# A change to a kernel

A Trainium2 kernel in raw Bass. Each change is traced through the code before it is run; then its result is given, and at the end why.

## The inputs

From the reference program:

~~~python
kernel_name = 'mk_conv_seq_d1_conv_nhwc256_r2_3cfb64'
_drawn_inputs = setup_inputs
def setup_inputs(seed: int=0):
    np.random.seed(seed)
    _w = jnp.asarray
    def _rec_inputs():
        import jax
        import jax.numpy as jnp
        _gk = jax.random.key(seed)
        x = -0.0003929 + 0.9999 * jax.random.normal(jax.random.fold_in(_gk, 1), (16, 32, 32, 128), jnp.float32)
        return x
    x = _rec_inputs()
    def _L0_conv_setup():
        import math
        import jax, jax.numpy as jnp
        import numpy as np
        B, H, W, C = (16, 32, 32, 128)
        _POS = [(-1, -1), (-1, 0), (-1, 1), (0, -1), (0, 0), (0, 1), (1, -1), (1, 0), (1, 1)]
        def _local_attn(hn, w_qkv, b_qkv):
            Bb, Hh, Ww, Cc = hn.shape
            qkv = jnp.einsum('bhwc,dc->bhwd', hn, w_qkv) + b_qkv
            q, k, v = jnp.split(qkv, 3, axis=-1)
            kp = jnp.pad(k, ((0, 0), (1, 1), (1, 1), (0, 0)))
            vp = jnp.pad(v, ((0, 0), (1, 1), (1, 1), (0, 0)))
            scale = 1.0 / math.sqrt(Cc)
            scores = jnp.stack([(q * kp[:, 1 + dy:1 + dy + Hh, 1 + dx:1 + dx + Ww, :]).sum(-1) for dy, dx in _POS], axis=-1) * scale
            w = jax.nn.softmax(scores, axis=-1)
            out = jnp.zeros_like(v)
            for i, (dy, dx) in enumerate(_POS):
                out = out + w[..., i:i + 1] * vp[:, 1 + dy:1 + dy + Hh, 1 + dx:1 + dx + Ww, :]
            return out
        key = jax.random.key(seed)
        ks = jax.random.split(key, 6)
        return {'h': jax.random.normal(ks[0], (B, H, W, C), jnp.float32), 'w_perc': jax.random.normal(ks[1], (3 * C, 1, 3, 3), jnp.float32) * 0.1, 'b_perc': jnp.zeros((3 * C,), jnp.float32), 'w_up1': jax.random.normal(ks[2], (2 * C, 3 * C, 1, 1), jnp.float32) * 0.02, 'b_up1': jnp.zeros((2 * C,), jnp.float32), 'w_up2': jax.random.normal(ks[3], (C, 2 * C, 1, 1), jnp.float32) * 0.02, 'b_up2': jnp.zeros((C,), jnp.float32), 'w_qkv': jax.random.normal(ks[4], (3 * C, C), jnp.float32) * 0.02, 'b_qkv': jnp.zeros((3 * C,), jnp.float32)}
    _L0_conv_all = _L0_conv_setup()
    _L0_conv_in = {k: v for k, v in _L0_conv_all.items() if k in ('w_perc', 'b_perc', 'w_up1', 'b_up1', 'w_up2', 'b_up2', 'w_qkv', 'b_qkv')}
    del _L0_conv_all
    return {'x': x, 'L0_conv_w_perc': _L0_conv_in['w_perc'], 'L0_conv_b_perc': _L0_conv_in['b_perc'], 'L0_conv_w_up1': _L0_conv_in['w_up1'], 'L0_conv_b_up1': _L0_conv_in['b_up1'], 'L0_conv_w_up2': _L0_conv_in['w_up2'], 'L0_conv_b_up2': _L0_conv_in['b_up2'], 'L0_conv_w_qkv': _L0_conv_in['w_qkv'], 'L0_conv_b_qkv': _L0_conv_in['b_qkv']}
def setup_inputs(seed=0):
    import zlib
    import numpy as np
    out = dict(_drawn_inputs(seed))
    spreads = {'L0_conv_b_perc': (0.0, 0.8),
     'L0_conv_b_up1': (0.0, 0.524),
     'L0_conv_b_up2': (0.0, 0.1),
     'L0_conv_b_qkv': (0.0, 0.1)}
    factors = {'L0_conv_w_perc': 3.011, 'L0_conv_w_up1': 2.804}
    for name, (base, spread) in spreads.items():
        noise = np.random.default_rng([zlib.crc32(name.encode()), seed]).standard_normal(out[name].shape)
        drawn = base * np.exp(spread * noise) if base else spread * noise
        out[name] = jnp.asarray(drawn.astype(out[name].dtype))
    for name, factor in factors.items():
        out[name] = (out[name] * factor).astype(out[name].dtype)
    return out
~~~

## The kernel

This version passes the check below. Parts that the changes do not touch are left out, as marked.

~~~python
from contextlib import ExitStack
import numpy as np
import concourse.bass as bass
from concourse import mybir
from concourse.alu_op_type import AluOpType as ALU
ACT = mybir.ActivationFunctionType
AX = mybir.AxisListType
F32 = mybir.dt.float32
F32R = mybir.dt.float32r
BF16 = mybir.dt.bfloat16
P = 128
B, H, W, C = 16, 32, 32, 128
PIX = H * W
TR = P // W
T = H // TR
CH = 512
NCH = PIX // CH
HID = 2 * C
# ... lines 19 to 23 left out
VT = C + 1
# ... lines 25 to 27 left out
WIN = W // K4
S = H * WIN
NJ = 6
ROWW = WIN + 2
# ... lines 32 to 36 left out
def place(col):
    return col % K4 * WIN + col // K4
def window_masks(dtype):
    m = np.full((P, T // 2 + 1, KEYS), NEG, dtype)
    m[:, :, NEAR:] = 0.0
    for kind in range(T // 2 + 1):
        for qy in range(TR):
            for qx in range(W):
                for dk in range(3):
                    if (kind == 0 and qy + dk == 0) or (kind == T // 2 and qy + dk == TR + 1):
                        continue
                    for kx in range(max(0, qx - 1), min(W, qx + 2)):
                        m[qy * W + place(qx), kind, dk * W + place(kx)] = 0.0
    return m
def zero_keys():
    z = np.full((P, T, NZ), NEG, np.float32)
    for i in range(T):
        for q in range(P):
            qy, qx = i * TR + q // W, q % WIN * K4 + q % W // WIN
            rows = 3 - (qy == 0) - (qy == H - 1)
            cols = 3 - (qx == 0) - (qx == W - 1)
            z[q, i, 0:9 - rows * cols] = 0.0
    return z
def build(nc, x_planes, x_rows, w_perc, b_perc, w1_c, b_up1, w2_c, b_up2, wqk_c, wv_c, b_qkv, ident_bf_c,
          mask_c, zero_c, out):
    with ExitStack() as ctx:
        def sb(name, shape, dt=F32):
            return ctx.enter_context(nc.sbuf_tensor(name, shape, dt))
        def sem(name):
            return ctx.enter_context(nc.semaphore(name))
        def psum(name, banks):
            return ctx.enter_context(nc.psum_tensor(name, [P, banks, CH], F32))
# ... lines 69 to 71 left out
        ident_bf = sb("ident_bf", [P, P], BF16)
# ... lines 73 to 79 left out
        w1T = sb("w1T", [P, 3, HID])
# ... lines 81 to 91 left out
        wg = sb("wg", [P, 3, 3, 3])
# ... lines 93 to 95 left out
        xp = sb("xp", [P, 2, K4, H, ROWW])
# ... lines 97 to 103 left out
        m13 = sb("m13", [P, CH])
        ps_sb = sb("ps_sb", [P, CH])
        ru_sb = sb("ru_sb", [P, CH])
# ... lines 107 to 129 left out
        def o_of(i):
            return o_rows.get(i, o_sb) if isinstance(i, int) else o_sb
        def h_of(i, par):
            return h_last[:, :] if isinstance(i, int) and i == B - 1 else h_around[:, par, :]
        def v_of(i, par):
            return v_last[:, :, :] if isinstance(i, int) and i == B - 1 else v_sb[:, par, :, :]
        def by_row(a):
            return a.rearrange("p (d o) -> p d o", d=3)
        v_flat = v_sb[:, 0, :, :].rearrange("p t c -> p (t c)")
        y_flat = y[:, :, :, :].rearrange("p h k s -> p (h k s)")
        hid_flat = hid[:, :, :].rearrange("p h c -> p (h c)")
        m_flat, s_flat, work_flat = (a[:, :, :].rearrange("p b c -> p (b c)") for a in (m_ps, s_ps, work))
# ... lines 142 to 147 stand in the diff
        TAPS = (0, 2)
        w1_in = [sem(f"w1_in{m}") for m in range(3)]
        filters_in = sem("filters_in")
        ident_in = sem("ident_in")
        biases_in = sem("biases_in")
        weights_in = sem("weights_in")
        x_loaded = [sem(f"x_loaded{i}") for i in range(2)]
        xr_loaded = [sem(f"xr_loaded{i}") for i in range(2)]
        stored = [sem(f"stored{i}") for i in range(2)]
        zeroed = sem("zeroed")
        wt_ready = sem("wt_ready")
        wt_copied = sem("wt_copied")
        b1_ready = sem("b1_ready")
        b1_done = sem("b1_done")
        z_base_done = sem("z_base_done")
# ... lines 163 to 168 stand in the diff
        sums_done = sem("sums_done")
        weff_done = sem("weff_done")
        end0_done = sem("end0_done")
        whi_done = sem("whi_done")
        wlo_done = sem("wlo_done")
        wlo_dve_done = sem("wlo_dve_done")
        primed = sem("primed")
        bq_wide_done = sem("bq_wide_done")
        consts_done = sem("consts_done")
# ... lines 178 to 182 left out
        o_ready = sem("o_ready")
# ... lines 184 to 199 left out
        rsum_done = sem("rsum_done")
        ptc_done = sem("ptc_done")
        pt_done = sem("pt_done")
        pt_moved = sem("pt_moved")
        pt_dve_done = sem("pt_dve_done")
        pt_pool_done = sem("pt_pool_done")
        o_done = sem("o_done")
# ... lines 207 to 217 left out
        pn_done = sem("pn_done")
# ... lines 219 to 224 left out
        def p_blocks(row, tiles=range(T)):
            for dk in range(3):
                shift, near = divmod(row + dk - 1, TR)
                first, end = max(tiles[0], -shift), min(tiles[-1] + 1, T - shift)
                yield (slice(row * W, (row + 1) * W), slice(first, end), slice(dk * W, (dk + 1) * W),
                       slice(near * W, (near + 1) * W), slice(first + shift, end + shift),
                       slice((near + 2 - dk) * W, (near + 3 - dk) * W))
        def steady(eng, body, last):
# ... lines 233 to 241 left out
            last()
# ... lines 243 to 259 left out
        def is_image(n, i):
            return isinstance(n, int) and n == i
        def m_bank(n, half, b):
            if is_image(n, 0):
# ... lines 264 to 266 left out
        def m_count(n, half, b):
            return 2 * b + half + 1 if is_image(n, 0) else n * 6 + (3 * half + b + 1)
        def from_image(n, base):
            return not isinstance(n, int) or n >= base
        block = ctx.enter_context(nc.Block())
        @block.sync
        def _(sp):
            def load(dst, src, **kw):
                sp.dma_start(dst, src, **kw).then_inc(weights_in, 16)
            def load_planes(n, par):
                sp.dma_start(xp[:, par, :, :, :].rearrange("p k r w -> p (k r w)"), x_planes[n]).then_inc(
                    x_loaded[par], 16)
            def load_rows(n, par):
# ... lines 280 to 285 stand in the diff
            load(bqk[:, :], b_qkv[0:2 * C].rearrange("(j p) -> p j", p=P), allow_slow_non_contiguous=True)
            load(bv[:, :], b_qkv[2 * C:3 * C].partition_broadcast(P))
            sp.dma_start(bp[:, :], b_perc.rearrange("(c m) -> c m", m=3)).then_inc(biases_in, 16)
            sp.dma_start(b1[:, :], b_up1.rearrange("(h p) -> p h", p=P),
                         allow_slow_non_contiguous=True).then_inc(biases_in, 16)
            sp.dma_start(b2[:, :], b_up2.rearrange("(p a) -> p a", a=1)).then_inc(biases_in, 16)
            load(mask_bf[:, :, :], mask_c)
            load(zeros[:, :, :], zero_c)
            load_planes(1, 1)
            load_rows(0, 0)
            load_rows(1, 1)
            def store_out(n):
                for g in range(2):
                    sp.wait_ge(o_done, n * 2 - 5 + g)
                    sp.dma_start(out[n - 3][:, g * CH:(g + 1) * CH],
# ... lines 301 to 306 stand in the diff
                for a in range(2):
                    cols = slice(CH + a * CH // 2, CH + (a + 1) * CH // 2)
                    sp.wait_ge(o_done, B * 2 + a)
                    sp.dma_start(out[B - 1][:, cols], o_of(B - 1)[:, cols]).then_inc(stored[1], 16)
            def move_p(n, par):
                if isinstance(n, int) and n == 2:
                    sp.wait_ge(zeroed, 5)
                sp.wait_ge(ptc_done, n * 2 - 2)
                for row in range(TR):
                    for rows, there, cols, to_rows, to_there, to_cols in p_blocks(row):
                        sp.dma_start(pt[to_rows, par, to_there, to_cols], ptc[rows, there, cols]).then_inc(pt_moved, 16)
            def body(n, par, conv, attn, store, more):
                if conv and (not isinstance(n, int) or n + 2 < B):
                    sp.wait_ge(ab_done, n * 2 + 2)
                    sp.wait_ge(fcge_done, n * 3 + 3)
                    load_planes(n + 2, par)
# ... lines 323 to 327 left out
                if store and from_image(n, 3):
                    store_out(n)
            steady(sp, body, store_late)
            for g in range(2):
                sp.wait_ge(stored[g], 16 * (B + g))
        @block.tensor
        def _(pe):
            def keep_busy(count):
                for _ in range(count):
# ... lines 337 to 348 stand in the diff
            def small_weights():
                pe.wait_ge(weights_in, 16 * N_W)
                wq, wk = wqk_in[:, 0, :], wqk_in[:, 1, :]
                pe.matmul(work[:, 2, P:2 * P], wq, wk, start=True, stop=True)
                pe.matmul(work[:, 2, 2 * P:2 * P + 1], wq, bqk[:, 1:2], start=True, stop=True)
                pe.matmul(work[:, 2, 2 * P + 1:2 * P + 2], wk, bqk[:, 0:1], start=True, stop=True)
                pe.wait_ge(biases_in, 48)
                for g in range(2):
                    for m in range(3):
                        last = pe.matmul(work[:, 2, g:g + 1], w1T[:, m, g * P:(g + 1) * P], bp[:, m:m + 1],
                                         start=(m == 0), stop=(m == 2))
                last.then_inc(b1_ready, 1)
# ... lines 361 to 363 left out
                for _ in range(3):
                    last = pe.matmul(m_ps[:, 2, S:CH], w1T[:, 0, 0:P], w1T[:, 0, 0:S], start=True, stop=True)
                last.then_inc(warm_done, 1)
            def products(n, par, half, j):
                b, col = M_PLACE[j]
                bank = m_bank(n, half, b)
                steps = [(dy, a, c) for dy in (1, 0, 2) for a, c in ((whi, thi), (whi, tlo), (wlo, thi))]
                for s, (dy, a, c) in enumerate(steps):
                    first, end = max(0, (1 - dy) * WIN), min(S, S + (1 - dy) * WIN)
                    by = (dy - 1) * WIN
                    last = pe.matmul(bank[:, col + first:col + end], a[:, j, dy, half * P:(half + 1) * P],
                                     c[:, par, T_PLACE[j], first + by:end + by], start=(s == 0),
                                     stop=(s == len(steps) - 1), skip_group_check=True)
                return last
            def unit(n, par, i):
# ... lines 379 to 384 left out
                if col == 0 and half == 0 and is_image(n, 1):
# ... lines 386 to 388 left out
                last = products(n, par, half, j)
                if col:
                    last.then_inc(m_ready, 1)
            def first_image():
# ... lines 393 to 406 left out
                for j, k in ((3, 3), (2, 4), (4, 5)):
                    pe.wait_ge(wlo_dve_done, k)
                    for half in range(2):
                        last = products(0, 0, half, j)
                        if j != 2:
                            last.then_inc(m_ready, 1)
# ... lines 413 to 415 left out
            def up(n):
                def add(c, w, half, h, **kw):
                    return pe.matmul(up_bank(n, c), w[:, half * C:(half + 1) * C], h[:, half, c * CH:(c + 1) * CH], **kw)
# ... lines 419 to 422 left out
                if is_image(n, 2):
# ... lines 424 to 432 left out
                if is_image(n, 1):
# ... lines 434 to 438 left out
            def project_q(n, hp, c, b):
                cols = slice(W + c * CH, W + (c + 1) * CH)
                pe.matmul(work[:, b, :], wqk[:, :], h_of(n - 1, hp)[:, cols], start=True, stop=True).then_inc(q_ready, 1)
            def project_q_parts(n, c):
                if from_image(n, 2):
                    pe.wait_ge(rmax_done, n * 8 + (4 * c - 12))
                if from_image(n, 3):
                    pe.wait_ge(o_done, n * 2 + (c - 5))
                cols = slice(c * CH, (c + 1) * CH)
                pe.wait_ge(h_hi_done, n * 2 + (c - 1))
                pe.matmul(s_ps[:, c, :], wqk_hi[:, :], h_hi[:, cols], start=True, stop=False)
                pe.matmul(s_ps[:, c, :], wqk_lo[:, :], h_hi[:, cols], start=False, stop=False)
                pe.wait_ge(h_lo_done, n * 2 + (c - 1))
                pe.matmul(s_ps[:, c, :], wqk_hi[:, :], h_lo[:, cols], start=False, stop=True).then_inc(q_ready, 1)
            def project_v(n, hp, part):
                for u, i in enumerate(V_PARTS[part]):
                    last = pe.matmul(v_bank(n, part)[:, u * VT:(u + 1) * VT], h_of(n - 1, hp)[:, W + i * P:W + (i + 1) * P], wvT[:, :],
                                     start=True, stop=True)
                last.then_inc(v_ready, 1)
            def score(n, hp, g):
                s = s_bank(g)[:, :, 0:NEAR]
                for u in range(4):
                    for row in range(TR):
                        q = ((4 * g + u) * TR + row) * W
                        last = pe.matmul(s[row * W:(row + 1) * W, u, :], q_sb[:, q:q + W],
                                         h_of(n - 1, hp)[:, q:q + NEAR], start=True, stop=True,
                                         skip_group_check=True)
                last.then_inc(s_ready, 1)
            def values(n, hp, g):
# ... lines 468 to 474 left out
                for i, first, end in blocks:
                    above = i * TR - 1
                    last = pe.matmul(o_bank(n, g)[:, (first - g * half) * W:(end - g * half) * W], v_of(n - 3, hp)[:, i, :],
                                     pt[:, hp, i, (first - above) * W:(end - above) * W], start=(i == blocks[0][0]),
                                     stop=(i == blocks[-1][0]), skip_group_check=True)
                last.then_inc(o_ready, 1)
            def last_attention():
                n, hp = B, 1
                pe.wait_ge(hid_done, n * 2 - 1)
                for c in range(NCH):
                    pe.wait_ge((m13_done, ru_done)[c], n * 2)
                    pe.matmul(up_bank(n, c), w2T[:, 0:C], hid[:, 0, c * CH:(c + 1) * CH], start=True, stop=False)
# ... lines 487 to 489 left out
                for c in range(NCH):
                    pe.wait_ge(hid_done, n * 2 + c)
                    pe.matmul(up_bank(n, c), w2T[:, C:2 * C], hid[:, 1, c * CH:(c + 1) * CH], start=False,
# ... lines 493 to 497 left out
                pe.wait_ge(o_done, n * 2 - 5)
# ... lines 499 to 502 left out
                pe.wait_ge(o_done, n * 2 - 7)
# ... lines 504 to 507 left out
                pe.wait_ge(o_done, n * 2 - 6)
                score(n, hp, 1)
                project_v(n, hp, 2)
                values(n, 1, 1)
                pe.wait_ge(z_done, n * 4 - 2)
                pe.wait_ge(pt_done, 6)
                pe.wait_ge(pt_dve_done, 6)
                for g in range(2):
                    values(n + 1, 0, g)
                pe.wait_ge(v_done, n * 3)
                pe.wait_ge(z_done, n * 4)
# ... lines 519 to 527 stand in the diff
                    if conv:
                        for i in which:
                            unit(n, par, i)
                if is_image(n, 0):
                    middle_tap()
                    small_weights()
                    first_image()
                    return
                units(0, 1, 2, 3)
                if is_image(n, 1):
# ... lines 538 to 546 left out
                if is_image(n, 1):
# ... lines 548 to 556 left out
                        project_q_parts(n, c)
                    pe.wait_ge(h_done, n * 2)
                    for part in range(3):
                        project_v(n, 1 - par, part)
                    for g in range(2):
                        pe.wait_ge(q_done, n * 2 + (g - 1))
                        score(n, 1 - par, g)
                if not is_image(n, 1):
                    units(9, 10, 11)
            steady(pe, body, last_attention)
# ... lines 567 to 573 stand in the diff
                act.wait_ge(tp_done, n * 2 + 2)
                for part in T_PARTS:
                    nc.scalar.copy(thi[:, par, part, :], t[:, part, :]).then_inc(thi_done, 1)
            def take_m13(n, half):
                act.wait_ge(m_ready, m_count(n, half, 0))
                if half or from_image(n, 1):
                    act.wait_ge(ru_done, n * 2 + half)
                nc.scalar.copy(m13[:, :], m_bank(n, half, 0)).then_inc(m13_done, 1)
            def gelu(n, half):
                act.wait_ge(y_part_done, n * 8 + (4 * half + 4))
# ... lines 584 to 586 left out
                if is_image(n, 1) and half:
                    act.wait_ge(hlo_dve_done, 1)
                elif from_image(n, 1):
                    act.wait_ge(hlo_done, n * 2 + (half - 1))
                nc.scalar.activation(hid[:, half, :].rearrange("p (r k s) -> p k r s", k=K4, s=WIN),
                                     y[:, half, :, :].rearrange("p k (r s) -> p k r s", s=WIN), ACT.Gelu,
                                     bias=b1eff[:, half:half + 1]).then_inc(hid_done, 1)
            def high_hid(n, half):
                act.wait_ge(hid_done, n * 2 + (half + 1))
# ... lines 596 to 603 stand in the diff
                nc.scalar.activation(primer[:, :], w1T[:, 0, 0:1], ACT.Gelu).then_inc(primed, 1)
            def prime_exp():
                act.wait_ge(primed, B + 1)
                nc.scalar.activation(primer[:, :], w1T[:, 0, 0:1], ACT.Exp).then_inc(primed, 1)
            act.wait_ge(zeroed, 1)
# ... lines 609 to 617 stand in the diff
                                         scale=wg[:, m, dy, 1:2]).then_inc(diag_done, 1)
            act.wait_ge(acc_done, 6)
            nc.scalar.mul(whi[:, 0, :, :], tap0, -1.5).then_inc(whi_done, 1)
            nc.scalar.mul(end0, tap0, -1.5).then_inc(end0_done, 1)
            high_t(0, 0)
            def high_weights(k, j):
                act.wait_ge(weff_done, k)
                nc.scalar.copy(whi[:, j, :, :], weff[j]).then_inc(whi_done, 1)
            high_weights(1, 1)
            act.wait_ge(sums_done, 2)
            nc.scalar.mul(whi[:, 5, :, :], acc[2], -6.0).then_inc(whi_done, 1)
# ... lines 629 to 640 left out
            def place(hp, row, tiles=range(T)):
                for rows, there, cols, to_rows, to_there, to_cols in p_blocks(row, tiles):
                    nc.scalar.copy(pt[to_rows, hp, to_there, to_cols], ptc[rows, there, cols]).then_inc(pt_done, 1)
            def place_p(n, par, rows):
                act.wait_ge(ptc_done, n * 2 - 2)
                act.wait_ge(o_ready, n * 2 - 6)
                for row in rows:
                    place(par, row)
            def exp(n, i):
                act.wait_ge(rmax_done, n * 8 + (i - 7))
                nc.scalar.activation(p_sb[:, i, 0:KEYS], p_sb[:, i, 0:KEYS], ACT.Exp, bias=negmax[:, i:i + 1],
                                     scale=-1.0, accum_out=p_sum[:, i:i + 1]).then_inc(p_done, 1)
            def high_h(n, hp, c):
# ... lines 654 to 656 left out
                nc.scalar.copy(h_hi[:, c * CH:(c + 1) * CH],
                               h_of(n - 1, hp)[:, W + c * CH:W + (c + 1) * CH]).then_inc(h_hi_done, 1)
            def take_q(n, c):
                act.wait_ge(q_ready, n * 2 + (c - 1))
                sums = work[:, 0 if c == 0 else 2, :] if is_last(n) else s_ps[:, c, :]
                nc.scalar.activation(q_sb[:, c * CH:(c + 1) * CH], sums,
                                     ACT.Identity, bias=bq_s[:, :]).then_inc(q_done, 1)
            def last_gelu():
                half, rows = H // 2, S // 2
                for c in range(NCH):
# ... lines 667 to 670 left out
                    nc.scalar.activation(hid[:, 1, c * CH:(c + 1) * CH].rearrange("p (r k s) -> p k r s", k=K4, s=WIN),
                                         y[:, 1, :, c * rows:(c + 1) * rows].rearrange("p k (r s) -> p k r s", s=WIN),
                                         ACT.Gelu, bias=b1eff[:, 1:2]).then_inc(hid_done, 1)
            def last():
# ... lines 675 to 677 left out
                place_p(n, 0, (0,))
                take_q(n, 0)
                place(0, 1)
                take_q(n, 1)
                for i in range(T):
                    exp(n, i)
                for g in range(2):
                    act.wait_ge(ptc_done, n * 2 + (g - 1))
                    if g == 0:
# ... lines 687 to 692 stand in the diff
                    high_t(1, 1)
                    take_m13(0, 1)
                    gelu(0, 0)
                    high_hid(0, 0)
                    prime_gelu()
                    return
                if is_image(n, 1):
                    take_m13(1, 0)
                    gelu(0, 1)
# ... lines 702 to 719 left out
                if is_image(n, 2):
# ... lines 721 to 730 left out
                if is_image(n, 3):
# ... lines 732 to 771 left out
            steady(act, body, last)
        @block.vector
        def _(dve):
            dve.wait_ge(filters_in, 16)
            nc.vector.tensor_scalar(wg[:, :, :, :], wp[:, :, :, :], -1 / 6, None, ALU.mult).then_inc(filters_done, 1)
            dve.wait_ge(filters_done, 1)
            def rows(a):
                return a.rearrange("p (r w) -> p r w", w=WIN)
            def transform_ab(n, par):
                d1, d2, d3, d4 = (xp[:, par, k, :, 1:WIN + 1] for k in range(K4))
                dve.wait_ge(x_loaded[par], n * 8 + (8 if par else 16))
                if from_image(n, 1):
                    dve.wait_ge(tlo_done, n * 2)
                nc.vector.scalar_tensor_tensor(out=rows(ab[:, 0, :]), in0=d2, scalar=-4.0, in1=d4, op0=ALU.mult,
                                               op1=ALU.add).then_inc(ab_done, 1)
                nc.vector.scalar_tensor_tensor(out=rows(ab[:, 1, :]), in0=d1, scalar=-4.0, in1=d3, op0=ALU.mult,
# ... lines 788 to 799 left out
            def low_h(n, hp):
                for c in range(NCH):
                    cols = slice(c * CH, (c + 1) * CH)
# ... lines 803 to 805 left out
                    nc.vector.tensor_tensor(h_lo[:, cols], h_of(n - 1, hp)[:, W + c * CH:W + (c + 1) * CH],
                                            h_hi[:, cols].bitcast(F32), ALU.subtract).then_inc(h_lo_done, 1)
# ... lines 808 to 810 left out
                                        ALU.subtract).then_inc(hlo_dve_done, 1)
            def low_weights(j, k):
                dve.wait_ge(whi_done, k)
                nc.vector.tensor_tensor(wlo[:, j, :, :], weff[j], whi[:, j, :, :].bitcast(F32),
                                        ALU.subtract).then_inc(wlo_dve_done, 1)
            def low_end(j, tap, by, k):
                dve.wait_ge(whi_done, k)
                nc.vector.scalar_tensor_tensor(out=wlo[:, j, :, :], in0=tap, scalar=by,
                                               in1=whi[:, j, :, :].bitcast(F32), op0=ALU.mult,
                                               op1=ALU.subtract).then_inc(wlo_dve_done, 1)
# ... lines 821 to 829 stand in the diff
                        nc.vector.scalar_tensor_tensor(out=to[:, dy, :], in0=w1T[:, m, :],
                                                       scalar=wg[:, m, dy, i:i + 1], in1=acc[i][:, dy, :],
                                                       op0=ALU.mult, op1=ALU.add).then_inc(acc_done, 1)
                        if k == 1 and m == 2 and dy == 0:
                            transform_ab(0, 0)
# ... lines 835 to 841 stand in the diff
            nc.vector.tensor_tensor(weff[1], sum02, acc[1], ALU.add).then_inc(weff_done, 1)
            nc.vector.scalar_tensor_tensor(out=mix02, in0=tap0, scalar=0.25, in1=acc[2], op0=ALU.mult,
                                           op1=ALU.add).then_inc(sums_done, 1)
            low_weights(1, 2)
            low_end(5, acc[2], -6.0, 3)
            dve.wait_ge(biases_in, 48)
            dve.wait_ge(consts_done, 2)
            dve.wait_ge(wt_copied, 2)
            dve.wait_ge(wa_hi_done, 1)
            nc.vector.tensor_tensor(b1eff[:, :], work[:, 2, 0:2], b1[:, :], ALU.add).then_inc(b1_done, 1)
            dve.wait_ge(sums_done, 2)
            dve.wait_ge(warm_done, 1)
            nc.vector.scalar_tensor_tensor(out=weff[3], in0=acc[1], scalar=-0.5, in1=mix02, op0=ALU.mult,
                                           op1=ALU.subtract).then_inc(weff_done, 1)
            nc.vector.tensor_tensor(weff[2], sum02, acc[1], ALU.subtract).then_inc(weff_done, 1)
            low_weights(3, 4)
            dve.wait_ge(weff_done, 3)
            nc.vector.scalar_tensor_tensor(out=weff[4], in0=acc[1], scalar=0.5, in1=mix02, op0=ALU.mult,
# ... lines 860 to 865 left out
            def combine(n, half):
                i = half + 1
                dve.wait_ge(m13_done, n * 2 + i)
                dve.wait_ge(m_ready, m_count(n, half, 1))
                if half or from_image(n, 1):
                    dve.wait_ge(y_part_done, n * 8 + 4 * half)
                nc.vector.tensor_tensor(ps_sb[:, :], m13[:, :], m_bank(n, half, 1), ALU.add).then_inc(ps_done, 1)
                nc.vector.tensor_tensor(ru_sb[:, :], m13[:, :], m_bank(n, half, 1), ALU.subtract).then_inc(ru_done, 1)
            def combine_y(n, half):
# ... lines 875 to 877 left out
                p, s, r, u = ps_sb[:, 0:S], ps_sb[:, S:CH], ru_sb[:, 0:S], ru_sb[:, S:CH]
# ... lines 879 to 901 left out
            def add_zero_keys(n, g, parts=range(2)):
                s = s_bank(g)
                if from_image(n, 2):
                    dve.wait_ge(ptc_done, n * 2 + (g - 3))
                dve.wait_ge(s_ready, n * 2 + (g - 1))
                for part, first, end in (Z_PARTS[g][k] for k in parts):
                    tiles = V_PARTS[part][first:end]
                    z = v_bank(n, part)[:, 0:len(V_PARTS[part]) * VT].rearrange("p (t c) -> p t c", c=VT)[:, first:end, C:VT]
                    dve.wait_ge(v_ready, n * 3 + (part - 2))
                    nc.vector.tensor_tensor(s[:, tiles[0] - 4 * g:tiles[-1] + 1 - 4 * g, NEAR:KEYS],
                                            z.to_broadcast([P, len(tiles), NZ]), z_base[:, tiles[0]:tiles[-1] + 1, :],
                                            ALU.add).then_inc(z_done, 1)
            def tile_max(g, u):
                i = 4 * g + u
                nc.vector.tensor_tensor_reduce(out=p_sb[:, i, 0:KEYS], in0=s_bank(g)[:, u, 0:KEYS],
                                               in1=mask_bf[:, g + u, :], scale=-1.0, scalar=-NEG, op0=ALU.add,
                                               op1=ALU.min, accum_out=negmax[:, i:i + 1]).then_inc(rmax_done, 1)
            def row_max(n, hp, g, part):
                dve.wait_ge(z_done, n * 4 + (2 * g - 2))
                take_v(n, hp, part)
                for u in range(4):
                    tile_max(g, u)
# ... lines 924 to 931 left out
            def turn_p(n, g):
                dve.wait_ge(pn_done, n * 2 + (g - 1))
                if is_last(n):
                    dve.wait_ge(pt_done, 6)
                    dve.wait_ge(pt_dve_done, 6)
                elif from_image(n, 2):
                    dve.wait_ge(pt_moved, n * MOVED - MOVED)
                tiles = slice(4 * g, 4 * g + 4)
                nc.vector.transpose(ptc[:, tiles, :], p_sb[:, tiles, 0:NEAR]).then_inc(ptc_done, 1)
            def add_h(n, hp, g):
                cols = slice(g * CH, (g + 1) * CH)
                dve.wait_ge(o_ready, n * 2 + (g - 5))
                if from_image(n, 4) and not (isinstance(n, int) and n > B):
                    dve.wait_ge(stored[g], n * 16 - 48)
                nc.vector.tensor_tensor(o_of(n - 3)[:, cols], o_bank(n, g), h_of(n - 3, hp)[:, W + g * CH:W + (g + 1) * CH],
                                        ALU.add).then_inc(o_done, 1)
            def place(hp, row, tiles=range(T)):
                for rows, there, cols, to_rows, to_there, to_cols in p_blocks(row, tiles):
                    nc.vector.tensor_copy(pt[to_rows, hp, to_there, to_cols],
                                          ptc[rows, there, cols]).then_inc(pt_dve_done, 1)
            def finish_last_y():
# ... lines 953 to 955 left out
                for c in range(NCH):
                    rows = slice(c * S // 2, (c + 1) * S // 2)
                    y03 = y[:, 1, 0:4:3, rows]
                    nc.vector.tensor_tensor(y03, y03, sums[:, :, rows], ALU.add).then_inc(y_done, 1)
            def last():
                n, hp = B, 1
                sum_h(n, 0, (0,))
                add_h(n, 1, 0)
                sum_h(n, 0, (1,))
                dve.wait_ge(ptc_done, n * 2 - 2)
                dve.wait_ge(o_ready, n * 2 - 6)
                place(0, 3)
                take_v(n, hp, 0)
                place(0, 2)
                add_zero_keys(n, 0, (0,))
                last_row_max(0, 1, (0, 1, 2))
                add_zero_keys(n, 0, (1,))
                last_row_max(0, 2, (3,))
                take_v(n, hp, 1)
                add_zero_keys(n, 1, (0,))
                last_row_max(1, 3, (0, 1))
                sums(n, 0)
                add_zero_keys(n, 1, (1,))
                last_row_max(1, 4, (2, 3))
# ... lines 980 to 993 stand in the diff
            def add_both_h():
                n = B + 1
                dve.wait_ge(o_ready, n * 2 - 4)
                nc.vector.tensor_tensor(o_of(n - 3).rearrange("p (g c) -> p g c", g=2), m_ps[:, 1:3, :],
                                        h_of(n - 3, 0)[:, W:W + PIX].rearrange("p (g c) -> p g c", g=2),
                                        ALU.add).then_inc(o_done, 2)
            def add_last_h():
                n, hp = B + 2, 1
                dve.wait_ge(o_ready, n * 2 - 4)
                for a in range(2):
                    cols = slice(CH + a * CH // 2, CH + (a + 1) * CH // 2)
                    nc.vector.tensor_tensor(o_of(n - 3)[:, cols], o_bank(n, 1)[:, a * CH // 2:(a + 1) * CH // 2],
                                            h_of(n - 3, hp)[:, W + cols.start:W + cols.stop],
                                            ALU.add).then_inc(o_done, 1)
            def sum_h(n, par, parts=range(NCH)):
                if from_image(n, 3) and not is_last(n):
                    dve.wait_ge(o_done, n * 2 - 4)
                dve.wait_ge(xr_loaded[1 - par], n * 8 + (8 if par else 0))
                for c in parts:
                    cols = slice(c * CH, (c + 1) * CH)
                    dve.wait_ge(up_ready, n * 2 + (c - 1))
                    nc.vector.scalar_tensor_tensor(out=h_of(n - 1, 1 - par)[:, W + c * CH:W + (c + 1) * CH],
                                                   in0=up_bank(n, c), scalar=b2[:, 0:1],
                                                   in1=xr[:, 1 - par, cols], op0=ALU.add,
# ... lines 1018 to 1026 stand in the diff
                    transform(1, 1)
                    combine(0, 0)
                    low_t(1, 1)
                    combine_y(0, 0)
                    finish_y(0, 0)
                    combine(0, 1)
                    combine_y(0, 1)
                    finish_y(0, 1)
                    return
                if is_image(n, 1):
                    combine(1, 0)
# ... lines 1038 to 1044 left out
                    combine(1, 1)
# ... lines 1046 to 1049 left out
                    combine(2, 0)
                    transform_ab(3, 1)
                    sums(1, 0)
                    sum_h(2, 0)
                    sums(1, 1)
                    turn_p(1, 0)
                    return
                if is_image(n, 2):
                    turn_p(1, 1)
                    low_h(2, 1)
                    transform(3, 1)
                    combine_y(2, 0)
# ... lines 1062 to 1068 stand in the diff
                    turn_p(2, 0)
                    sums(2, 1)
                    combine(3, 0)
                    turn_p(2, 1)
                    return
                if is_image(n, 3):
                    for g in range(2):
                        add_h(3, 0, g)
                    transform_ab(4, 0)
                    transform(4, 0)
# ... lines 1079 to 1084 left out
                    combine(3, 1)
                    sums(3, 0)
                    combine_y(3, 1)
                    turn_p(3, 0)
                    sums(3, 1)
                    finish_y(3, 1)
                    turn_p(3, 1)
# ... lines 1092 to 1094 left out
                if conv:
                    combine(n, 0)
                if attn:
                    for g in range(2):
                        add_h(n, 1 - par, g)
# ... lines 1100 to 1114 left out
                if conv:
                    combine(n, 1)
                if before_last(n):
# ... lines 1118 to 1120 left out
                    for g in range(2):
                        turn_p(n, g)
                    return
                if attn:
                    turn_p(n, 0)
# ... lines 1126 to 1128 left out
                if attn:
                    turn_p(n, 1)
                if conv:
                    finish_y(n, 1)
            steady(dve, body, last)
        @block.gpsimd
        def _(pool):
# ... lines 1136 to 1140 left out
            def differences(n, par):
                def plane(k, shift=0):
                    return xp[:, par, k, :, 1 + shift:WIN + 1 + shift]
                def rows(a):
                    return a.rearrange("p (r w) -> p r w", w=WIN)
                pool.wait_ge(x_loaded[par], n * 8 + (8 if par else 16))
                if from_image(n, 1):
                    pool.wait_ge(td_done, n * 4)
                nc.gpsimd.tensor_tensor(fc[:, :, :].rearrange("p a (r w) -> p a r w", w=WIN),
                                        xp[:, par, 2:4, :, 1:WIN + 1], xp[:, par, 0:2, :, 1:WIN + 1],
                                        ALU.subtract).then_inc(fcge_done, 1)
                nc.gpsimd.tensor_tensor(rows(ge[:, 0, :]), plane(3, -1), plane(1), ALU.subtract).then_inc(fcge_done, 1)
                nc.gpsimd.tensor_tensor(rows(ge[:, 1, :]), plane(0, 1), plane(2), ALU.subtract).then_inc(fcge_done, 1)
# ... lines 1154 to 1163 left out
            def low_hid(n, half):
# ... lines 1165 to 1167 left out
                nc.gpsimd.tensor_tensor(hid_lo[:, half, :], hid[:, half, :], hid_hi[:, half, :].bitcast(F32),
                                        ALU.subtract).then_inc(hlo_done, 2 if is_image(n, 0) else 1)
            def normalise(n, g):
                tiles = slice(4 * g, 4 * g + 4)
                pool.wait_ge(rsum_done, n * 2 + (g - 1))
                nc.gpsimd.tensor_tensor(p_sb[:, tiles, 0:NEAR], p_sb[:, tiles, 0:NEAR],
                                        rsum[:, tiles].unsqueeze(2).to_broadcast([P, 4, NEAR]),
                                        ALU.mult).then_inc(pn_done, 1)
# ... lines 1176 to 1190 left out
            def body(n, par, conv, attn, store, more):
                if is_image(n, 0):
# ... lines 1193 to 1198 left out
                if is_image(n, 1):
# ... lines 1200 to 1208 left out
                if is_image(n, 3):
                    low_hid(2, 1)
                    sums_ab(4)
                elif not is_image(n, 2):
# ... lines 1213 to 1215 left out
                        low_hid(n - 1, 1)
                if conv and (not isinstance(n, int) or n + 2 < B):
                    pool.wait_ge(tlo_done, n * 2 + 4)
                    differences(n + 2, par)
                if more:
                    low_hid(n, 0)
                for c in range(NCH):
                    if attn:
                        normalise(n, c)
# ... lines 1225 to 1233 stand in the diff
_INS = ["x", "L0_conv_w_perc", "L0_conv_b_perc", "L0_conv_w_up1", "L0_conv_b_up1", "L0_conv_w_up2",
        "L0_conv_b_up2", "L0_conv_w_qkv", "L0_conv_b_qkv"]
def kernel(**inputs):
    import concourse.bacc as bacc
    import ml_dtypes
    from concourse.bass_utils import run_bass_kernel_spmd as run
    nc = bacc.Bacc("TRN2", target_bir_lowering=False, num_devices=1)
    given = {name: np.asarray(inputs[name]) for name in _INS}
    x = given["x"]
    planes = np.zeros((B, C, K4, H, ROWW), np.float32)
    planes[:, :, :, :, 1:WIN + 1] = x.reshape(B, H, WIN, K4, C).transpose(0, 4, 3, 1, 2)
    arrays = {
        "x_planes": planes.reshape(B, C, K4 * PLANE),
# ... lines 1247 to 1265 left out
    rows = r.results[0]["out"].reshape(B, C, H, K4, WIN)
    return np.ascontiguousarray(rows.transpose(0, 2, 4, 3, 1)).reshape(B, H, W, C)
~~~

## The check

Each version is built for the chip and then run in the instruction-level simulator with its race detector on. The run must end, and the outputs must be finite and agree with the reference within bounds. A version can fail by a data race, a semaphore race, a deadlock, NaN or inf, wrong values, a read of memory that it has not written, or a refusal by the build. The simulator fills memory that was never written with NaN and refuses most reads of bytes that still belong to an earlier tile.

## Change 1, to the kernel above

~~~diff
--- before.py
+++ after.py
@@ -142,6 +142,7 @@
         tap0, sum02, mix02 = (by_row(a[:, 0:3 * HID]) for a in (q_sb, v_flat, o_sb))
         acc = [m_ps[:, :, 0:HID], by_row(work_flat[:, 0:3 * HID]), by_row(s_flat[:, 0:3 * HID])]
         diag = y_flat[:, 0:9 * P].rearrange("p (m d c) -> p m d c", m=3, d=3)
+        row_diag = y_flat[:, 9 * P:12 * P].rearrange("p (m c) -> p m c", m=3)
         end0 = by_row(ptc[:, :, :].rearrange("p t k -> p (t k)"))
         weff = {1: by_row(m_flat[:, 0:3 * HID]), 3: by_row(m_flat[:, 3 * HID:6 * HID]),
                 2: by_row(hid_flat[:, 0:3 * HID]), 4: acc[1]}
@@ -163,6 +164,8 @@
         filters_done = sem("filters_done")
         diag_done = sem("diag_done")
         tap1_done = sem("tap1_done")
+        tap2_done = sem("tap2_done")
+        row_diag_done = sem("row_diag_done")
         first_done = sem("first_done")
         acc_done = sem("acc_done")
         warm_done = sem("warm_done")
@@ -280,6 +283,7 @@
                 sp.dma_start(xr[:, par, :], x_rows[n]).then_inc(xr_loaded[par], 16)
             for m in range(3):
                 sp.dma_start(w1T[:, m, :], w1_c[:, m * HID:(m + 1) * HID]).then_inc(w1_in[m], 16)
+            load_planes(0, 0)
             load(w2T[:, :], w2_c)
             load(wqk_in[:, :, :].rearrange("p j c -> p (j c)"), wqk_c)
             load(wv_in[:, :], wv_c)
@@ -301,6 +305,8 @@
                                  o_sb[:, g * CH:(g + 1) * CH]).then_inc(stored[g], 16)
             def store_late():
                 for i, (n, g) in enumerate(LATE):
+                    if n == B - 2:
+                        continue
                     sp.wait_ge(o_done, (B - 3) * 2 + i + 1)
                     sp.dma_start(out[n][:, g * CH:(g + 1) * CH],
                                  o_of(n)[:, g * CH:(g + 1) * CH]).then_inc(stored[g], 16)
@@ -337,12 +343,16 @@
                     pe.matmul(work[:, 2, HID + 8:CH], w1T[:, 0, 0:P], w1T[:, 0, 8:HID], start=True, stop=True)
             def middle_tap():
                 pe.wait_ge(w1_in[0], 16)
-                keep_busy(6)
+                keep_busy(3)
                 for m in (1, 2):
                     pe.wait_ge(w1_in[m], 16)
+                for m in range(3):
+                    pe.wait_ge(row_diag_done, m + 1)
+                    last = pe.matmul(acc[2][:, 2, :], row_diag[:, m, :], w1T[:, m, :], start=(m == 0), stop=(m == 2))
+                last.then_inc(tap2_done, 1)
                 for dy in range(3):
-                    pe.wait_ge(diag_done, 3 * dy + 3)
                     for m in range(3):
+                        pe.wait_ge(diag_done, 3 * dy + m + 1)
                         last = pe.matmul(acc[1][:, dy, :], diag[:, m, dy, :], w1T[:, m, :], start=(m == 0),
                                          stop=(m == 2))
                 last.then_inc(tap1_done, 1)
@@ -519,9 +529,8 @@
                 pe.wait_ge(rmax_done, n * 8 - 4)
                 for g in range(2):
                     pe.wait_ge(pt_done, 12 + 6 * g)
-                    pe.wait_ge(pt_dve_done, 12 + 3 * g)
-                    if g:
-                        pe.wait_ge(pt_pool_done, 3)
+                    pe.wait_ge(pt_dve_done, 9 + 6 * g)
+                    pe.wait_ge(pt_pool_done, 3)
                     values(n + 2, 1, g)
             def body(n, par, conv, attn, store, more):
                 def units(*which):
@@ -567,7 +576,6 @@
         @block.scalar
         def _(act):
             act.dma_start(wp[:, :, :, :], w_perc.rearrange("(c m) a y x -> c m (a y) x", m=3)).then_inc(filters_in, 16)
-            act.dma_start(xp[:, 0, :, :, :].rearrange("p k r w -> p (k r w)"), x_planes[0]).then_inc(x_loaded[0], 16)
             act.dma_start(ident_bf[:, :], ident_bf_c).then_inc(ident_in, 16)
             def high_t(n, par):
                 act.wait_ge(td_done, n * 4 + 4)
@@ -596,8 +604,8 @@
                 if from_image(n, 1):
                     act.wait_ge(up_ready, n * 2)
                 nc.scalar.copy(hid_hi[:, half, :], hid[:, half, :]).then_inc(hhi_done, 1)
-            def first_products(i):
-                for dy in range(3):
+            def first_products(i, rows=range(3)):
+                for dy in rows:
                     nc.scalar.activation(acc[i][:, dy, :], w1T[:, 0, :], ACT.Copy,
                                          scale=wg[:, 0, dy, i:i + 1]).then_inc(first_done, 1)
             def prime_gelu():
@@ -609,9 +617,12 @@
             nc.scalar.activation(primer[:, :], h_around[:, 0, 0:1], ACT.Gelu).then_inc(primed, 1)
             act.wait_ge(w1_in[0], 16)
             act.wait_ge(filters_done, 1)
-            for i in TAPS:
-                first_products(i)
+            first_products(0)
             act.wait_ge(ident_in, 16)
+            for m in range(3):
+                nc.scalar.activation(row_diag[:, m, :], ident_bf[:, :], ACT.Copy,
+                                     scale=wg[:, m, 2, 2:3]).then_inc(row_diag_done, 1)
+            first_products(2, range(2))
             for dy in range(3):
                 for m in range(3):
                     nc.scalar.activation(diag[:, m, dy, :], ident_bf[:, :], ACT.Copy,
@@ -687,6 +698,10 @@
                         act.wait_ge(o_ready, n * 2 - 4)
                     for row in (0, 1):
                         place(1, row, range(4 * g, 4 * g + 4))
+                act.wait_ge(o_done, (B - 1) * 2)
+                for g in range(2):
+                    act.dma_start(out[B - 2][:, g * CH:(g + 1) * CH],
+                                  o_of(B - 2)[:, g * CH:(g + 1) * CH]).then_inc(stored[g], 16)
             def body(n, par, conv, attn, store, more):
                 if is_image(n, 0):
                     take_m13(0, 0)
@@ -821,9 +836,9 @@
             for k, i in enumerate(TAPS):
                 for m in (1, 2):
                     dve.wait_ge(w1_in[m], 16)
-                    for dy in range(3):
+                    for dy in range(3 - k):
                         if m == 1:
-                            dve.wait_ge(first_done, dy + 1 if k == 0 else 6)
+                            dve.wait_ge(first_done, dy + 1 if k == 0 else 5)
                         else:
                             dve.wait_ge(acc_done, 6 * k + dy + 1)
                         to = tap0 if i == 0 and m == 2 else acc[i]
@@ -835,7 +850,8 @@
             transform(0, 0)
             dve.wait_ge(weights_in, 16 * N_W)
             nc.vector.tensor_copy(bq_wide[:, :], bqk[:, 0:1].to_broadcast([P, P])).then_inc(bq_wide_done, 1)
-            dve.wait_ge(acc_done, 12)
+            dve.wait_ge(acc_done, 10)
+            dve.wait_ge(tap2_done, 1)
             nc.vector.tensor_tensor(sum02, tap0, acc[2], ALU.add).then_inc(sums_done, 1)
             dve.wait_ge(tap1_done, 1)
             dve.wait_ge(sums_done, 1)
@@ -980,14 +996,14 @@
                 take_v(n, hp, 2)
                 turn_p(n, 0)
                 sums(n, 1)
+                add_h(n, 1, 1)
+                turn_p(n, 1)
                 dve.wait_ge(ptc_done, n * 2 - 1)
                 dve.wait_ge(o_ready, n * 2 - 4)
                 place(1, 2, range(0, 4))
-                turn_p(n, 1)
-                place(1, 3, range(0, 4))
                 dve.wait_ge(ptc_done, n * 2)
-                place(1, 2, range(4, 8))
-                add_h(n, 1, 1)
+                for row in (2, 3):
+                    place(1, row, range(4, 8))
                 add_both_h()
                 add_h(n + 2, 1, 0)
                 add_last_h()
@@ -1018,9 +1034,12 @@
                                                    op1=ALU.add).then_inc(h_done, 1)
             def softmax_front(n, par):
                 take_v(n, 1 - par, 0)
-                for g in range(2):
-                    add_zero_keys(n, g)
-                    row_max(n, 1 - par, g, g + 1)
+                add_zero_keys(n, 0)
+                row_max(n, 1 - par, 0, 1)
+                if is_image(n, 2):
+                    combine(2, 1)
+                add_zero_keys(n, 1)
+                row_max(n, 1 - par, 1, 2)
             def body(n, par, conv, attn, store, more):
                 if is_image(n, 0):
                     transform_ab(1, 1)
@@ -1062,7 +1081,6 @@
                     finish_y(2, 0)
                     low_t(3, 1)
                     softmax_front(2, 0)
-                    combine(2, 1)
                     sums(2, 0)
                     combine_y(2, 1)
                     finish_y(2, 1)
@@ -1225,9 +1243,10 @@
             def last():
                 for g in range(2):
                     normalise(B, g)
-                pool.wait_ge(ptc_done, B * 2)
+                pool.wait_ge(pn_done, B * 2)
+                pool.wait_ge(ptc_done, B * 2 - 1)
                 pool.wait_ge(o_ready, B * 2 - 4)
-                for rows, there, cols, to_rows, to_there, to_cols in p_blocks(3, range(4, 8)):
+                for rows, there, cols, to_rows, to_there, to_cols in p_blocks(3, range(0, 4)):
                     nc.gpsimd.tensor_copy(pt[to_rows, 1, to_there, to_cols],
                                           ptc[rows, there, cols]).then_inc(pt_pool_done, 1)
             steady(pool, body, last)
~~~

### Trace

1. The hunks, in order.
- `row_diag`: a view of `y_flat`, columns 1152..1535.
- Two new semaphores: `tap2_done`, `row_diag_done`.
- `load_planes(0, 0)` moves from the scalar queue to the sync queue (`xp` parity 0, `x_loaded[0]`).
- `store_late` skips image 14; the scalar queue stores it at the end (`stored[g]`).
- `middle_tap`: three matmuls now form row 2 of `acc[2]`, and the `diag_done` waits become finer.
- Last attention: the `pt_dve_done` and `pt_pool_done` thresholds change.
- `first_products` loses row 2 of tap 2; `first_done` and `acc_done` counts change.
- DVE `last()`: `add_h(n, 1, 1)` and `turn_p(n, 1)` come earlier, and placement of row 3 changes hands.
- `combine(2, 1)` moves inside `softmax_front`.
- Pool copies row 3 of tiles 0..3 instead of 4..7.

2. `row_diag` space. `y` is indexed `[P, 2, K4, S]` with S = 32*8 = 256, so there are 2048 columns. Diag uses 0..1151 and `row_diag` 1152..1535: disjoint and inside. ACT writes each block before `row_diag_done`; PE waits for m+1 before reading block m. Later `y` writes on DVE (`combine_y(0, 1)` covers 1024 up) follow `dve.wait_ge(tap2_done, 1)`. Aliases of `y` in the omitted declarations cannot be checked.

3. The value of the new row. The old row was the sum over m of w1T[:, m] times wg[:, m, 2, 2]. The new diagonal has `scale=wg[:, m, 2, 2:3]`, and diag.T @ w1T scales row p by that number. `start` on m=0 and `stop` on m=2 accumulate the three terms. The value agrees.

4. Is there a bank conflict on `acc[2]`? It is `s_flat[:, 0:768]`: rows 0 and 1 fill bank 0 (512 columns), row 2 starts bank 1. PE writes bank 1 only; ACT `first_products(2, range(2))` and the DVE accumulation use bank 0. The Trainium skill's PSUM page says collisions are per bank and quadrant and that a start flag clears bits only in its own bank, so these accesses may overlap in time. Tap 1 goes to `work` banks 0 and 1, and `keep_busy` to bank 2.

5. Counts for taps. `first_done` reaches 3 + 2 = 5; DVE waits dy+1 for tap 0 and 5 for tap 2, so ACT has left bank 0 before DVE touches it. `acc_done`: tap 0 gives 6; tap 2, m=1 gives 7, 8; m=2 waits 7 and 8, then gives 9, 10. `acc_done` 10 and `tap2_done` 1 precede `sum02`. ACT's read of `acc[2]` waits `sums_done` 2, which is after the DVE wait on `tap2_done`. ACT's `acc_done, 6` still means tap 0 complete. No printed waiter asks for 11 or 12.

6. `middle_tap` order. ACT issues `first_products(0)`, three `row_diag`, two products, then nine `diag`. PE takes the row diagonals first, then waits `diag_done` 1..9, matching ACT's order. No cycle: ACT waits only on inputs and filters there.

7. `load_planes(0, 0)` gives `x_loaded[0]` the same +16, and sync issues it after the w1 loads without a wait. Threshold n*8+16 = 16 for image 0 and 32 for image 2 still hold.

8. Stores. `o_done` after image 14 is 30, and ACT waits `(B - 1) * 2` = 30; `add_both_h` adds 2, taking 28 to 30. Can the ACT increments meet an earlier `stored` wait? `add_h(16, ...)` waits 16*16-48 = 208, thirteen stores, images 0..12. Image 14's stores need `o_done` 30, which comes after both of those instructions on DVE. The final waits of 256 and 272 need every store from both queues, so mixing queues is harmless. The contents of `LATE` are left out; `enumerate` still advances over the skipped entries, so the remaining thresholds stand.

9. Tail placement counts. Each (row, tile range) yields three blocks, dk 0..2, none empty: row 3, tiles 4..7, dk=2 has shift 1 and range 4..6. DVE: 6 from parity 0, then row 2 tiles 0..3 gives 9, then rows 2 and 3 tiles 4..7 give 12, 15. Pool row 3 tiles 0..3 gives 3. ACT gives 12 then 18. PE for g=0 waits 12, 9, 3; for g=1 18, 15, 3. Query row 15 with dk=2 lands in `pt` tile 4, from Pool, covered by `pt_pool_done` 3. Both halves are complete.

10. Tail races. Pool reads `ptc` tiles 0..3 after `ptc_done` 31, while `turn_p(16, 1)` writes tiles 4..7: disjoint. `turn_p` waits `pt_done` 6 and `pt_dve_done` 6, covering old `ptc` readers. Every new write to `pt` parity 1 (DVE, ACT, Pool) waits `o_ready` 28, that is `values(16, 1, 1)` finished. DVE waits 31 before row 2 tiles 0..3 and 32 before tiles 4..7. Pool's copy is legal: SBUF only.

11. Does the earlier `add_h(n, 1, 1)` block? It needs `o_ready` 2*16-4 = 28. PE reaches `values(16, 1, 1)` after `score` and `project_v(2)`, whose results DVE has already consumed through `take_v(n, hp, 2)`. No printed PE wait before it needs later DVE work. `turn_p(16, 1)` needs `pn_done` 32, from Pool after `sums(n, 1)`, already issued. `o_done` order remains 27, 28, 30, 31, 32, 33.

12. `combine(2, 1)` now precedes the second half of the scores. It waits `m13_done` 6, `m_ready` 12+5 = 17 and `y_part_done` 20; the last comes from `combine_y(2, 0)`, ahead on DVE. Could it form a cycle? It would if ACT ran `exp(2, 4..7)` before `take_m13(2, 1)`, since those exponentials wait for the `rmax_done` that now follows. That ACT order is in the omitted image-2 lines. On PE, the second bank pair of half 1 is completed in `units(9, 10, 11)` after both scores, and the scores need `q_done`, not the delayed row maxima. `take_m13(2, 1)` itself needs `m_ready` 16 and `ru_done` 5, both ahead. `ps_sb` and `ru_sb` were last read by `combine_y(2, 0)`, ordered by `y_part_done`. Printed lines show no cycle; this remains the one open risk.

13. Weighing. The counts, values and orderings printed all close. The riskiest new access is the PE write to row 2 of `acc[2]` beside ACT and DVE; it is closed by the bank split and `dve.wait_ge(tap2_done, 1)`. The residual risk is a deadlock through the hidden ACT order at image 2. The forecast is a pass.

Verdict before the run: it passes the check (chance of passing: 75 in 100).

### Result

The version passed the check. It also gave the right result on a Trainium2 chip.

## Why change 1 passed

A near version failed with a data race:

~~~text
RaceCondition: Serialization hazard (Pool instruction with Q7 core 6 reading SBUF partitions 96-111 then Pool instruction with Q7 core 0 reading SBUF partitions 96-111): the earlier instruction is Pool instruction #156 and engine Pool is only synchronized with Pool instructions through #155 when the current instruction issues; two Q7 cores both reading, or both writing, the same 16 SBUF partitions at the same time can corrupt data and hang the Pool engine (seen on trn2 hardware). Make the Pool engine wait for the earlier instruction's completion before it issues the current one.
Earlier instruction:
[cut]
~~~

From that version to this one:

~~~diff
--- before.py
+++ after.py
@@ -1244,4 +1244,5 @@
                 for g in range(2):
                     normalise(B, g)
+                pool.wait_ge(pn_done, B * 2)
                 pool.wait_ge(ptc_done, B * 2 - 1)
                 pool.wait_ge(o_ready, B * 2 - 4)
~~~

The weakest place is the Pool engine's `last()`. `normalise(B, 1)` covers all 128 partitions, so core 6 reads 96–111. The row 3 `tensor_copy` that follows starts its source at partition 96. Q7 cores are counted from the operand's start partition, so core 0 reads 96–111 there.

The rule comes from the message: two cores must not read, or write, the same 16 partitions at once. The skill's GPSIMD page adds that consecutive Pool instructions are no barrier between cores.

In the near version the copy waited for `ptc_done` at `B * 2 - 1`, 31. That is `turn_p(16, 0)`, which needs from Pool only `pn_done` 31, the first normalise. `o_ready` 28 says nothing about the second. The message is cut before naming the earlier instruction, #156, but it must be `normalise(B, 1)`: `ptc_done` 31 covers `normalise(B, 0)`, and no other Pool compute instruction stands between that and the copies.

`pool.wait_ge(pn_done, B * 2)` waits for 32, the completion of both. The kernel before the change was protected by `pool.wait_ge(ptc_done, B * 2)`: `turn_p(16, 1)` itself waits for `pn_done` 32. Lowering that wait to 31 removed the protection, and the added line restores it. The three copies all use 32 rows from partition 96 as source, so the same cores read the same partitions.

The trace in hindsight. The forecast was right. One detail of step 1 is false: the `pt_pool_done` threshold does not change; it stays 3 and is now waited for at both values of `g`, where before it was waited for only at `g` = 1. Step 12 names `combine_y(2, 0)` as the source of `y_part_done` 20, but the lines that raise that semaphore are left out. The recounted values hold: `first_done` 5, `acc_done` 10, `pt_dve_done` 9 and 15, `m_ready` 17, `o_done` 30.

The deciding risk was missed. Step 10 checks the Pool copy as "disjoint" tiles of `ptc`, by `o_ready` 28 for its writes to `pt`, and as "legal: SBUF only"; it never asks which Q7 cores read partitions 96–127 after `normalise(B, 1)`. Step 1 does not list the added `pn_done` wait, and step 13 names the PE write to `acc[2]` as riskiest.

Step 12 rested on left-out ACT and PE order at image 2; the pass settles that there is no deadlock. Steps 2 and 8 also left omitted lines open (aliases of `y`, the contents of `LATE`); the run shows no failure from either.

To carry over. When a wait on the Pool queue is lowered or moved, check whether it also kept an earlier Pool instruction complete. Where the next Pool instruction starts at another partition, count the Q7 cores from each operand's start partition and look for two cores on the same 16 partitions.
